# A change to a kernel

A Trainium2 kernel in Tile for eight cores. Each change is traced through the code before it is run; then its result is given, and at the end why.

## The inputs

From the reference program:

~~~python
kernel_name = 'mk_decoder_preln_d1_seqx_r4_874529'
~~~

The reference program's inputs, by name, type and shape, before any split over the cores:

~~~text
x: bfloat16 [2, 1024, 256]
ctx_1024: bfloat16 [2, 77, 256]
L0_attn_g1: bfloat16 [256]
L0_attn_Wq: bfloat16 [1024, 256]
L0_attn_Wkv: bfloat16 [128, 256]
L0_attn_Wout: bfloat16 [256, 1024]
L0_attn_g2: bfloat16 [256]
L0_xattn_W_q: bfloat16 [256, 256]
L0_xattn_b_q: bfloat16 [256]
L0_xattn_W_k: bfloat16 [256, 256]
L0_xattn_b_k: bfloat16 [256]
L0_xattn_W_v: bfloat16 [256, 256]
L0_xattn_b_v: bfloat16 [256]
L0_xattn_W_out: bfloat16 [256, 256]
L0_xattn_b_out: bfloat16 [256]
L0_ffn_w_router: bfloat16 [256, 4]
L0_ffn_w_v: bfloat16 [4, 256, 2048]
L0_ffn_w_proj: bfloat16 [4, 1024, 256]
~~~

## The kernel

This version passes the check below.

~~~python
import math
import concourse.bass as bass
import concourse.tile as tile
from concourse import masks, mybir
A = mybir.AluOpType
AF = mybir.ActivationFunctionType
BF = mybir.dt.bfloat16
F32 = mybir.dt.float32
X = mybir.AxisListType.X
EPS = 1e-5
def bc(ap, axis, n):
    sh = list(ap.shape)
    sh[axis] = n
    return ap.broadcast_to(sh)
def flat(ap):
    return ap.rearrange("p a b -> p (a b)")
def input_shard_spec():
    return {"x": ("core_a", None, None), "ctx_1024": ("core_a", None, None)}
def kernel(tc, ins, outs):
    nc = tc.nc
    out = outs[0]
    pid = nc.partition_id()
    j = nc.snap(pid % 4)
    x, ctx = ins["x"], ins["ctx_1024"]
    V, S, G, T = nc.vector, nc.scalar, nc.gpsimd, nc.tensor
    with tc.sbuf_pool(name="c", bufs=1) as c, tc.sbuf_pool(name="w", bufs=2) as w, \
            tc.psum_pool(name="ps", bufs=1) as ps:
        def bank(tag, dt=F32):
            n = 1024 if tag in "SV" else 512
            return ps.tile([128, n if dt == F32 else 2 * n], dt, name=tag, tag=tag, bufs=2 if tag == "S" else 1)
        S.preload_act_table_set("natural_log_exp_and_others")
        xo = c.tile([128, 2, 256], BF, name="xo")
        xk = c.tile([128, 8, 256], BF, name="xk")
        wq = c.tile([128, 8, 256], BF, name="wq")
        wkv = c.tile([128, 256], BF, name="wkv")
        g1 = c.tile([128, 2], BF, name="g1")
        xs = x[0].rearrange("(i j) d -> j i d", j=4)
        xsj = xs[bass.ds(j, 1)].rearrange("j (t p) d -> p (j t) d", p=128)
        xkv = x[0].rearrange("(k p) d -> p k d", p=128)
        sy = nc.sync
        nc.scalar.dma_start(out=wkv[:], in_=ins["L0_attn_Wkv"][:, :])
        nc.scalar.dma_start(out=wq[:], in_=ins["L0_attn_Wq"][:].rearrange("(m p) d -> p m d", p=128))
        sy.dma_start(out=xk[:, 0:4, :], in_=xkv[:, 0:4, :])
        sy.dma_start(out=xo[:], in_=xsj)
        sy.dma_start(out=g1[:], in_=ins["L0_attn_g1"][:].rearrange("(t p) -> p t", p=128))
        sy.dma_start(out=xk[:, 4:8, :], in_=xkv[:, 4:8, :])
        cx = c.tile([77, 256], BF, name="cx")
        sy.dma_start(out=cx[:], in_=ctx[0])
        wx = {}
        for n in ("k", "q", "v", "out"):
            wx[n] = c.tile([128, 2, 256], BF, name="wx" + n)
            sy.dma_start(out=wx[n][:], in_=ins["L0_xattn_W_" + n][:].rearrange("(t p) d -> p t d", p=128))
        wout = c.tile([128, 2, 1024], BF, name="wout")
        sy.dma_start(out=wout[:], in_=ins["L0_attn_Wout"][:].rearrange("(t p) d -> p t d", p=128))
        bq = c.tile([128, 2], BF, name="bq")
        sy.dma_start(out=bq[:], in_=ins["L0_xattn_b_q"][:].rearrange("(t p) -> p t", p=128))
        bk = c.tile([128, 2], BF, name="bk")
        sy.dma_start(out=bk[:], in_=ins["L0_xattn_b_k"][:].rearrange("(t p) -> p t", p=128))
        bvb = c.tile([77, 256], BF, name="bvb")
        sy.dma_start(out=bvb[:], in_=bc(ins["L0_xattn_b_v"][:].unsqueeze(0), 0, 77))
        g2b = c.tile([128, 256], BF, name="g2b")
        sy.dma_start(out=g2b[:], in_=bc(ins["L0_attn_g2"][:].unsqueeze(0), 0, 128))
        bob = c.tile([128, 256], BF, name="bob")
        sy.dma_start(out=bob[:], in_=bc(ins["L0_xattn_b_out"][:].unsqueeze(0), 0, 128))
        wr = c.tile([128, 2, 4], BF, name="wr")
        sy.dma_start(out=wr[:], in_=ins["L0_ffn_w_router"][:].rearrange("(t p) e -> p t e", p=128))
        wv, wp = [], []
        for e in range(4):
            t_ = c.tile([128, 2, 2048], BF, name=f"wv{e}")
            sy.dma_start(out=t_[:], in_=ins["L0_ffn_w_v"][e].rearrange("(t p) h -> p t h", p=128))
            wv.append(t_)
            t_ = c.tile([128, 8, 256], BF, name=f"wp{e}")
            sy.dma_start(out=t_[:], in_=ins["L0_ffn_w_proj"][e].rearrange("(t p) h -> p t h", p=128))
            wp.append(t_)
        zz = c.tile([128, 512], BF, name="zz")
        V.memset(zz[:], 0.0)
        pz = bank("Y")
        for _ in range(9):
            T.matmul(pz[:], lhsT=zz[:, 0:128], rhs=zz[:], start=True, stop=True)
        ident = c.tile([128, 128], BF, name="ident")
        masks.make_identity(nc, ident[:])
        epsb = c.tile([128, 1], F32, name="epsb")
        G.memset(epsb[:], EPS)
        eps2 = c.tile([128, 1], F32, name="eps2")
        G.memset(eps2[:], EPS * EPS)
        mhalf = c.tile([128, 1], F32, name="mhalf")
        G.memset(mhalf[:], -0.5)
        ln4 = c.tile([128, 1], F32, name="ln4")
        G.memset(ln4[:], math.log(4.0))
        tiny = c.tile([128, 1], F32, name="tiny")
        G.memset(tiny[:], 1e-37)
        B2 = c.tile([128, 128], BF, name="B2")
        G.memset(B2[:], 0.0)
        G.memset(B2[0:64, 0:64], 1.0)
        G.memset(B2[64:128, 64:128], 1.0)
        vaug = c.tile([128, 8, 65], BF, name="vaug")
        G.memset(vaug[:, :, 64:65], 1.0)
        jt = c.tile([128, 32], F32, name="jt")
        G.iota(jt[:], pattern=[[4, 32]], base=0, channel_multiplier=-1, allow_small_or_imprecise_dtypes=True)
        bm = c.tile([128, 8], BF, name="bm")
        G.memset(bm[:], 1.0)
        G.affine_select(out=bm[:], in_=bm[:], pattern=[[-16, 8]], compare_op=A.is_ge, fill=0.0, base=0, channel_multiplier=1)
        G.affine_select(out=bm[:], in_=bm[:], pattern=[[16, 8]], compare_op=A.is_ge, fill=0.0, base=15, channel_multiplier=-1)
        iota4 = c.tile([128, 4], F32, name="iota4")
        G.iota(iota4[:], pattern=[[1, 4]], base=0, channel_multiplier=0, allow_small_or_imprecise_dtypes=True)
        mask = c.tile([128, 32], BF, name="mask")
        thr = c.tile([128, 4, 32], F32, name="thr")
        for jj in range(4):
            V.tensor_scalar(thr[:, jj, :], jt[:], float(jj), 0.0, A.add, A.is_ge)
        V.tensor_copy(mask[:], flat(thr[:, bass.ds(j, 1), :]))
        ptiles = {}
        for d in range(4):
            ptiles[d] = [c.tile([128, 8, 128], BF, name=f"P{d}_{b}") for b in range(4 if d == 0 else 2)]
            for t_ in ptiles[d]:
                if d:
                    G.memset(t_[:, :, 0:32 * d], 0.0)
        lg = []
        for t in range(2):
            t_ = c.tile([128, 8], F32, name=f"lg{t}")
            G.memset(t_[:], -3.0e38)
            lg.append(t_)
        def stats(src_, mv):
            st = w.tile([128, 6], F32, name="st", bufs=4)
            V.bn_stats(st[:], src_)
            V.bn_aggr(mv, st[:])
        def rstd(dst, var):
            ve = w.tile([128, 1], F32, name="ve")
            V.tensor_scalar(ve[:], var, EPS, None, A.add)
            G.tensor_tensor(dst, ve[:], mhalf[:], A.pow)
        def cp(eng, d, s_):
            if eng is S:
                S.copy(d, s_)
            else:
                eng.tensor_copy(d, s_)
        mv = c.tile([128, 10, 2], F32, name="mv")
        rx = c.tile([128, 10], F32, name="rx")
        g1f = c.tile([128, 2], F32, name="g1f")
        xnT = c.tile([128, 2, 1024], BF, name="xnT")
        xoT = c.tile([128, 2, 256], BF, name="xoT")
        wkT = c.tile([128, 2, 2, 64], BF, name="wkT")
        wkvT = c.tile([128, 2, 128], BF, name="wkvT")
        wqT = c.tile([128, 2, 1024], BF, name="wqT")
        khT = c.tile([128, 1024], BF, name="khT")
        rk = c.tile([128, 8], F32, name="rk")
        qh = c.tile([128, 8, 256], BF, name="qh")
        woutT = c.tile([128, 8, 256], BF, name="woutT")
        def src(i):
            return xo[:, i, :] if i < 2 else xk[:, i - 2, :]
        def ln_group(grp, tag, eng):
            lo, hi = grp[0], grp[-1] + 1
            for i in grp:
                stats(src(i), mv[:, i, :])
            S.activation(rx[:, lo:hi], mv[:, lo:hi, 1], AF.Ln, bias=eps2[:], scale=1.0 + EPS)
            S.activation(rx[:, lo:hi], rx[:, lo:hi], AF.Exp, scale=-0.5)
            pt = bank(tag, BF)
            n_ = len(grp) * 128
            for k_, i in enumerate(grp):
                xn = w.tile([128, 256], BF, name="xn", bufs=4)
                V.tensor_scalar(xn[:], src(i), mv[:, i, 0:1], rx[:, i:i + 1], A.subtract, A.mult)
                for t in range(2):
                    o = t * n_ + k_ * 128
                    T.transpose(pt[:, o:o + 128], xn[:, t * 128:(t + 1) * 128], ident[:])
            d = xoT[:, :, lo * 128:hi * 128] if lo < 2 else xnT[:, :, (lo - 2) * 128:(hi - 2) * 128]
            cp(eng, d, pt[:, 0:2 * n_].rearrange("p (t q) -> p t q", t=2))
        def kv_group(grp, tk, tv):
            ksl = slice(grp * 512, (grp + 1) * 512)
            if tk == tv:
                b_ = bank(tk)
                pkT, pk = b_[:, 0:512], b_[:, 512:1024]
            else:
                pkT, pk = bank(tk)[:], bank(tv)[:]
            for n_ in range(4):
                kb = grp * 4 + n_
                for t in range(2):
                    T.matmul(pk[:, n_ * 128:(n_ + 1) * 128], lhsT=xnT[:, t, kb * 128:(kb + 1) * 128], rhs=wkvT[:, t, :],
                             start=(n_ == 0 and t == 0), stop=True, skip_group_check=True)
            for t in range(2):
                T.matmul(pkT, lhsT=wkT[:, t].rearrange("p a b -> p (a b)"), rhs=xnT[:, t, ksl], start=(t == 0), stop=(t == 1))
            pkv = pk.rearrange("p (n two d) -> p n two d", n=4, two=2)
            sq = w.tile([128, 4, 64], F32, name="sq")
            S.activation(sq[:], pkv[:, :, 0, :], AF.Square)
            S.copy(khT[:, ksl], pkT)
            rg = rk[:, grp * 4:grp * 4 + 4]
            V.tensor_reduce(rg, sq[:], X, A.add)
            V.tensor_scalar(rg, rg, 1e-24, None, A.max)
            S.activation(rg, rg, AF.Ln)
            S.activation(rg, rg, AF.Exp, scale=-0.5, bias=ln4[:])
            V.tensor_copy(vaug[:, grp * 4:grp * 4 + 4, 0:64], pkv[:, :, 1, :])
        def q_half(t, mh, tq, ssb):
            tok = slice(t * 128, (t + 1) * 128)
            pq = bank(tq)
            for m_ in range(4):
                m = mh * 4 + m_
                for tt in range(2):
                    T.matmul(pq[:, m_ * 128:(m_ + 1) * 128], lhsT=wqT[:, tt, m * 128:(m + 1) * 128],
                             rhs=xoT[:, tt, tok], start=(tt == 0 and m_ == 0), stop=True, skip_group_check=True)
            sq2 = w.tile([128, 512], BF, name="sq2")
            S.activation(sq2[:], pq[:, 0:512], AF.Square)
            T.matmul(ssb, lhsT=B2[:], rhs=sq2[:], start=True, stop=True)
            rq = w.tile([128, 512], F32, name="rq")
            S.activation(rq[:], ssb, AF.Ln, bias=tiny[:])
            S.activation(rq[:], rq[:], AF.Exp, scale=-0.5, bias=ln4[:])
            V.scalar_tensor_tensor(qh[:, mh * 4:mh * 4 + 4, tok], rq[:].rearrange("p (m q) -> p m q", m=4), 6.4e13,
                                   pq[:, 0:512].rearrange("p (m q) -> p m q", m=4), A.min, A.mult)
        V.tensor_copy(g1f[:], g1[:])
        ln_group((0,), "C", S)
        pw = bank("Y", BF)
        for t in range(2):
            T.transpose(pw[:, t * 128:(t + 1) * 128], wkv[:, t * 128:(t + 1) * 128], ident[:])
        for t in range(2):
            V.tensor_scalar(wkvT[:, t, :], pw[:, t * 128:(t + 1) * 128], g1f[:, t:t + 1], None, A.mult)
        for dup in range(2):
            G.tensor_copy(wkT[:, :, dup, :], wkvT[:, :, 0:64])
        ln_group((2, 3, 4, 5), "S", S)
        pw = bank("V", BF)
        for t in range(2):
            for m in range(8):
                T.transpose(pw[:, (t * 8 + m) * 128:(t * 8 + m + 1) * 128], wq[:, m, t * 128:(t + 1) * 128], ident[:])
            S.activation(wqT[:, t, :], pw[:, t * 1024:(t + 1) * 1024], AF.Copy, scale=g1f[:, t:t + 1])
        kv_group(0, "S", "S")
        ssb = bank("V")
        for mh in range(2):
            q_half(0, mh, "S", ssb[:, mh * 512:(mh + 1) * 512])
        cnt = {0: 0, 1: 0, 2: 0, 3: 0}
        def attention(t):
            on = c.tile([128, 16, 64], BF, name=f"on{t}")
            for mh in range(2):
                pv = bank("V")
                kbs = list(range(4 * t, 4 * t + 4)) + list(range(4 * t))
                for kb in kbs:
                    d = max(kb - 4 * t, 0)
                    lo = 32 * d
                    n_ = 128 - lo
                    sp = bank("S")
                    for par in range(2):
                        T.matmul(sp[:, par * 512:par * 512 + 4 * n_].rearrange("p (m q) -> p m q", m=4),
                                 lhsT=khT[par * 64:par * 64 + 64, kb * 128:(kb + 1) * 128],
                                 rhs=qh[par * 64:par * 64 + 64, mh * 4:mh * 4 + 4, t * 128 + lo:t * 128 + 128],
                                 start=True, stop=True)
                    P = ptiles[d][cnt[d] % len(ptiles[d])]
                    cnt[d] += 1
                    sv = sp[:].rearrange("p (a f) -> p a f", a=2)[:, :, 0:4 * n_]
                    S.activation(P[:, :, lo:128], sv if d == 0 else sv.rearrange("p a (m q) -> p a m q", m=4), AF.Exp,
                                 scale=rk[:, kb:kb + 1])
                    if kb >= 4 * t:
                        G.tensor_tensor(P[:, :, lo:lo + 32], P[:, :, lo:lo + 32], bc(mask[:].unsqueeze(1), 1, 8), A.mult)
                    for s_ in range(8):
                        o = (s_ // 4) * 512 + (s_ % 4) * 65
                        T.matmul(pv[:, o:o + 65], lhsT=P[:, s_, :], rhs=vaug[:, kb, :],
                                 start=(kb == kbs[0] and s_ % 4 == 0), stop=(kb == kbs[-1]), skip_group_check=True)
                pvv = pv[:].rearrange("p (a f) -> p a f", a=2)[:, :, 0:260].rearrange("p a (m d) -> p a m d", m=4)
                rl = w.tile([128, 2, 4], F32, name="rl")
                V.reciprocal(rl[:], pvv[:, :, :, 64])
                onv = on[:].rearrange("p (m a) d -> p a m d", a=2)
                for par in range(2):
                    V.tensor_tensor(onv[:, par, mh * 4:mh * 4 + 4, :], pvv[:, par, :, 0:64],
                                    bc(rl[:, par].unsqueeze(2), 2, 64), A.mult)
            return on
        ctxT = c.tile([128, 2, 77], BF, name="ctxT")
        kz = c.tile([128, 2, 8, 77], BF, name="kz")
        v2a = c.tile([77, 16, 17], BF, name="v2a")
        wT = {n: c.tile([128, 2, 256], BF, name="wT" + n) for n in ("k", "v", "q", "out")}
        def xprep():
            for a_ in ("k", "v"), ("q", "out"):
                pt = bank("Y", BF)
                for i_, n in enumerate(a_):
                    for t in range(2):
                        for o in range(2):
                            f = ((i_ * 2 + t) * 2 + o) * 128
                            T.transpose(pt[:, f:f + 128], wx[n][:, o, t * 128:(t + 1) * 128], ident[:])
                    V.tensor_copy(flat(wT[n][:]), pt[:, i_ * 512:(i_ + 1) * 512])
                if a_[0] == "k":
                    pt = bank("Y", BF)
                    for t in range(2):
                        T.transpose(pt[:, t * 128:t * 128 + 77], cx[:, t * 128:(t + 1) * 128], ident[:77, :77])
                    V.tensor_copy(ctxT[:], pt[:, 0:256].rearrange("p (t k) -> p t k", k=128)[:, :, 0:77])
                    pk = bank("Y")
                    for o in range(2):
                        for t in range(2):
                            T.matmul(pk[:, o * 77:(o + 1) * 77], lhsT=wT["k"][:, t, o * 128:(o + 1) * 128], rhs=ctxT[:, t, :],
                                     start=(o == 0 and t == 0), stop=True, skip_group_check=True)
                    for t in range(2):
                        T.matmul(pk[0:77, 256:512], lhsT=ctxT[:, t, :], rhs=wT["v"][:, t, :], start=False, stop=(t == 1),
                                 skip_group_check=True)
                    k2 = c.tile([128, 2, 77], BF, name="k2")
                    for o in range(2):
                        V.tensor_scalar(k2[:, o, :], pk[:, o * 77:(o + 1) * 77], bk[:, o:o + 1], None, A.add)
                    G.memset(v2a[:, :, 16:17], 1.0)
                    V.tensor_tensor(v2a[:, :, 0:16], pk[0:77, 256:512].rearrange("p (h d) -> p h d", d=16),
                                    bvb[:].rearrange("p (h d) -> p h d", d=16), A.add)
                    for o in range(2):
                        G.tensor_tensor(kz[:, o], bc(k2[:, o, :].unsqueeze(1), 1, 8), bc(bm[:].unsqueeze(2), 2, 77), A.mult)
            for h_ in range(2):
                pt = bank("Y", BF)
                for k_ in range(4):
                    for t in range(2):
                        f = (k_ * 2 + t) * 128
                        T.transpose(pt[:, f:f + 128], wout[:, t, (h_ * 4 + k_) * 128:(h_ * 4 + k_ + 1) * 128], ident[:])
                V.tensor_copy(flat(woutT[:, h_ * 4:h_ * 4 + 4, :]), pt[:])
        def ln_T(xsrc, dst):
            mvv = w.tile([128, 2], F32, name="mvv")
            stats(xsrc, mvv[:])
            r = w.tile([128, 1], F32, name="rr")
            rstd(r[:], mvv[:, 1:2])
            xn = w.tile([128, 256], BF, name="xn2")
            V.tensor_scalar(xn[:], xsrc, mvv[:, 0:1], r[:], A.subtract, A.mult)
            pt = bank("C", BF)
            for t in range(2):
                T.transpose(pt[:, t * 128:(t + 1) * 128], xn[:, t * 128:(t + 1) * 128], ident[:])
            V.tensor_copy(dst, pt[:, 0:256].rearrange("p (t q) -> p t q", t=2))
        x2 = c.tile([128, 2, 256], F32, name="x2")
        xnT3 = c.tile([128, 2, 2, 128], BF, name="xnT3")
        ohs = [c.tile([128, 4], F32, name=f"oh{t}") for t in range(2)]
        def chain(t, on):
            oT = w.tile([128, 8, 128], BF, name="oT")
            po = None
            for mh in range(2):
                pt = bank("CV"[mh], BF)
                for k_ in range(4):
                    kt = mh * 4 + k_
                    T.transpose(pt[:, k_ * 128:(k_ + 1) * 128], flat(on[:, 2 * kt:2 * kt + 2, :]), ident[:])
                V.tensor_copy(flat(oT[:, mh * 4:mh * 4 + 4, :]), pt[:, 0:512])
                if mh == 0:
                    po = bank("C")
                for k_ in range(4):
                    kt = mh * 4 + k_
                    T.matmul(po[:, 0:256], lhsT=oT[:, kt, :], rhs=woutT[:, kt, :], start=(kt == 0), stop=(kt == 7))
            mvv = w.tile([128, 2], F32, name="mvv")
            stats(po[:, 0:256], mvv[:])
            t1 = w.tile([128, 256], F32, name="t1")
            V.scalar_tensor_tensor(t1[:], po[:, 0:256], mvv[:, 0:1], g2b[:], A.subtract, A.mult)
            r = w.tile([128, 1], F32, name="rr")
            rstd(r[:], mvv[:, 1:2])
            x1 = w.tile([128, 256], F32, name="x1")
            V.scalar_tensor_tensor(x1[:], t1[:], r[:], xo[:, t, :], A.mult, A.add)
            x1b = w.tile([128, 256], F32, name="x1b")
            G.tensor_tensor(x1b[:], x1[:], bob[:], A.add)
            xnT2 = w.tile([128, 2, 128], BF, name="xnT2")
            ln_T(x1[:], xnT2[:])
            pq = bank("C")
            for o in range(2):
                for tt in range(2):
                    T.matmul(pq[:, o * 128:(o + 1) * 128], lhsT=wT["q"][:, tt, o * 128:(o + 1) * 128], rhs=xnT2[:, tt, :],
                             start=(o == 0 and tt == 0), stop=True, skip_group_check=True)
            q2T = w.tile([128, 2, 128], BF, name="q2T")
            for o in range(2):
                V.tensor_scalar(q2T[:, o, :], pq[:, o * 128:(o + 1) * 128], bq[:, o:o + 1], None, A.add)
            P2 = w.tile([77, 16, 128], BF, name="P2")
            g = 4 if t == 0 else 8
            for i_ in range(16 // g):
                sp = bank("YC"[i_ % 2] if t == 0 else "V")
                for h_ in range(g):
                    h = i_ * g + h_
                    T.matmul(sp[0:77, h_ * 128:(h_ + 1) * 128], lhsT=kz[:, h // 8, h % 8, :], rhs=q2T[:, h // 8, :],
                             start=(h_ % 4 == 0), stop=True, skip_group_check=True)
                S.activation(flat(P2[:, i_ * g:i_ * g + g, :]), sp[0:77, 0:g * 128], AF.Exp, scale=0.25)
            pv = bank("YC"[t])
            for h in range(16):
                T.matmul(pv[:, h * 17:(h + 1) * 17], lhsT=P2[:, h, :], rhs=v2a[:, h, :], start=(h == 0), stop=True,
                         skip_group_check=True)
            pvv = pv[:, 0:272].rearrange("p (h d) -> p h d", d=17)
            rl = w.tile([128, 16], F32, name="rl2")
            V.reciprocal(rl[:], pvv[:, :, 16])
            o2 = w.tile([128, 16, 16], BF, name="o2")
            V.tensor_tensor(o2[:], pvv[:, :, 0:16], bc(rl[:].unsqueeze(2), 2, 16), A.mult)
            o2T = w.tile([128, 2, 128], BF, name="o2T")
            pt = bank("C", BF)
            for q in range(2):
                T.transpose(pt[:, q * 128:(q + 1) * 128], flat(o2[:, 8 * q:8 * q + 8, :]), ident[:])
            V.tensor_copy(flat(o2T[:]), pt[:, 0:256])
            px = bank("C")
            for q in range(2):
                T.matmul(px[:, 0:256], lhsT=o2T[:, q, :], rhs=wT["out"][:, q, :], start=(q == 0), stop=(q == 1))
            V.tensor_tensor(x2[:, t, :], px[:, 0:256], x1b[:], A.add)
            ln_T(x2[:, t, :], xnT3[:, t])
            pl = bank("C")
            for tt in range(2):
                T.matmul(pl[:, 0:4], lhsT=xnT3[:, t, tt, :], rhs=wr[:, tt, :], start=(tt == 0), stop=(tt == 1))
            V.tensor_copy(lg[t][:, 0:4], pl[:, 0:4])
            mx = w.tile([128, 8], F32, name="mx")
            V.max(mx[:], lg[t][:])
            ix = w.tile([128, 8], mybir.dt.uint32, name="ix")
            V.max_index(ix[:], mx[:], lg[t][:])
            ixf = w.tile([128, 1], F32, name="ixf")
            V.tensor_copy(ixf[:], ix[:, 0:1])
            V.tensor_scalar(ohs[t][:], iota4[:], ixf[:], 0.5 if t == 0 else 1.0, A.is_equal, A.mult)
        y = c.tile([128, 2, 256], BF, name="y")
        def moe(t):
            tags = "SS" if t == 0 else "SSV"
            for e in range(4):
                hT = w.tile([128, 8, 128], BF, name="hT", bufs=3)
                for u in range(2):
                    pg = bank(tags[(2 * e + u) % len(tags)])
                    for half in range(2):
                        for n_ in range(4):
                            col = half * 1024 + (u * 4 + n_) * 128
                            for tt in range(2):
                                T.matmul(pg[:, half * 512 + n_ * 128:half * 512 + (n_ + 1) * 128],
                                         lhsT=wv[e][:, tt, col:col + 128], rhs=xnT3[:, t, tt, :],
                                         start=(n_ == 0 and tt == 0), stop=True, skip_group_check=True)
                    hv = flat(hT[:, u * 4:u * 4 + 4, :])
                    sg = w.tile([128, 512], BF, name="sg")
                    if t == 0:
                        th = w.tile([128, 512], BF, name="th")
                        S.activation(th[:], pg[:, 0:512], AF.Tanh, scale=0.5)
                        vb = w.tile([128, 512], BF, name="vb")
                        S.copy(vb[:], pg[:, 512:1024])
                        V.scalar_tensor_tensor(sg[:], th[:], 1.0, pg[:, 0:512], A.add, A.mult)
                        G.tensor_tensor(hv, vb[:], sg[:], A.mult)
                    else:
                        S.activation(sg[:], pg[:, 0:512], AF.Silu)
                        V.tensor_tensor(hv, pg[:, 512:1024], sg[:], A.mult)
                py = bank("Y")
                for k in range(8):
                    T.matmul(py[:, 0:256], lhsT=hT[:, k, :], rhs=wp[e][:, k, :], start=(k == 0), stop=(k == 7))
                V.scalar_tensor_tensor(y[:, t, :] if e == 3 else x2[:, t, :], py[:, 0:256], ohs[t][:, e:e + 1], x2[:, t, :],
                                       A.mult, A.add)
        on0 = attention(0)
        ln_group((1,), "C", V)
        ln_group((6, 7, 8, 9), "Y", V)
        kv_group(1, "C", "Y")
        for mh in range(2):
            ssb = bank("Y")
            q_half(1, mh, "C", ssb[:, 0:512])
        xprep()
        chain(0, on0)
        on1 = attention(1)
        chain(1, on1)
        moe(0)
        moe(1)
        every = c.tile([128, 8, 512], BF, name="every")
        with tc.collective(replica_groups=[list(range(8))], shared_outs=[every[:]], sems=1) as cc:
            (recv,) = cc.sems
            cc.remote_dma_broadcast_einops(every[:], flat(y[:]), remote_sem=recv, repeat="R p f -> S p R f")
            cc.wait_inc(recv, 16, acquire=[every[:]])
        ov = out[:].rearrange("b (t p j) d -> p b j t d", t=2, p=128, j=4)
        for b in range(2):
            for jj in range(4):
                nc.sync.dma_start(out=ov[:, b, jj], in_=every[:, b * 4 + jj, :].rearrange("p (t d) -> p t d", t=2))
~~~

## The check

Each version is built for the chip and then run in the instruction-level simulator with its race detector on. The run must end, and the outputs must be finite and agree with the reference within bounds. A version can fail by a data race, a semaphore race, a deadlock, NaN or inf, wrong values, a read of memory that it has not written, or a refusal by the build. The simulator fills memory that was never written with NaN and refuses most reads of bytes that still belong to an earlier tile. Tile gives a tile its slot at its first write; tiles of one tag take their slots in the order in which the code first writes them, while other ready work may be reordered; a deadlock over slots is found when the kernel is built.

## Change 1, to the kernel above

~~~diff
--- before.py
+++ after.py
@@ -38,11 +38,13 @@
         xsj = xs[bass.ds(j, 1)].rearrange("j (t p) d -> p (j t) d", p=128)
         xkv = x[0].rearrange("(k p) d -> p k d", p=128)
         sy = nc.sync
+        wqv = ins["L0_attn_Wq"][:].rearrange("(m p) d -> p m d", p=128)
+        nc.scalar.dma_start(out=xk[:, 0:4, :], in_=xkv[:, 0:4, :])
         nc.scalar.dma_start(out=wkv[:], in_=ins["L0_attn_Wkv"][:, :])
-        nc.scalar.dma_start(out=wq[:], in_=ins["L0_attn_Wq"][:].rearrange("(m p) d -> p m d", p=128))
-        sy.dma_start(out=xk[:, 0:4, :], in_=xkv[:, 0:4, :])
+        nc.scalar.dma_start(out=wq[:, 0:4, :], in_=wqv[:, 0:4, :])
         sy.dma_start(out=xo[:], in_=xsj)
         sy.dma_start(out=g1[:], in_=ins["L0_attn_g1"][:].rearrange("(t p) -> p t", p=128))
+        sy.dma_start(out=wq[:, 4:8, :], in_=wqv[:, 4:8, :])
         sy.dma_start(out=xk[:, 4:8, :], in_=xkv[:, 4:8, :])
         cx = c.tile([77, 256], BF, name="cx")
         sy.dma_start(out=cx[:], in_=ctx[0])
@@ -74,9 +76,10 @@
             wp.append(t_)
         zz = c.tile([128, 512], BF, name="zz")
         V.memset(zz[:], 0.0)
-        pz = bank("Y")
-        for _ in range(9):
-            T.matmul(pz[:], lhsT=zz[:, 0:128], rhs=zz[:], start=True, stop=True)
+        def idle(dst, n, cols=256):
+            for _ in range(n):
+                T.matmul(dst[:, 0:cols], lhsT=zz[:, 0:128], rhs=zz[:, 0:cols], start=True, stop=True)
+        idle(bank("Y"), 6, 512)
         ident = c.tile([128, 128], BF, name="ident")
         masks.make_identity(nc, ident[:])
         epsb = c.tile([128, 1], F32, name="epsb")
@@ -89,6 +92,14 @@
         G.memset(ln4[:], math.log(4.0))
         tiny = c.tile([128, 1], F32, name="tiny")
         G.memset(tiny[:], 1e-37)
+        sel = c.tile([128, 2], BF, name="sel")
+        G.memset(sel[:], 0.0)
+        G.memset(sel[0:64, 0:1], 1.0)
+        G.memset(sel[64:128, 1:2], 1.0)
+        E16 = c.tile([16, 1024], BF, name="E16")
+        G.memset(E16[:], 1.0)
+        G.affine_select(out=E16[:], in_=E16[:], pattern=[[1, 1024]], compare_op=A.is_ge, fill=0.0, base=0, channel_multiplier=-64)
+        G.affine_select(out=E16[:], in_=E16[:], pattern=[[-1, 1024]], compare_op=A.is_ge, fill=0.0, base=63, channel_multiplier=64)
         B2 = c.tile([128, 128], BF, name="B2")
         G.memset(B2[:], 0.0)
         G.memset(B2[0:64, 0:64], 1.0)
@@ -137,7 +148,6 @@
         g1f = c.tile([128, 2], F32, name="g1f")
         xnT = c.tile([128, 2, 1024], BF, name="xnT")
         xoT = c.tile([128, 2, 256], BF, name="xoT")
-        wkT = c.tile([128, 2, 2, 64], BF, name="wkT")
         wkvT = c.tile([128, 2, 128], BF, name="wkvT")
         wqT = c.tile([128, 2, 1024], BF, name="wqT")
         khT = c.tile([128, 1024], BF, name="khT")
@@ -146,10 +156,11 @@
         woutT = c.tile([128, 8, 256], BF, name="woutT")
         def src(i):
             return xo[:, i, :] if i < 2 else xk[:, i - 2, :]
+        def ln_stats(grp):
+            for i in grp:
+                stats(src(i), mv[:, i, :])
         def ln_group(grp, tag, eng):
             lo, hi = grp[0], grp[-1] + 1
-            for i in grp:
-                stats(src(i), mv[:, i, :])
             S.activation(rx[:, lo:hi], mv[:, lo:hi, 1], AF.Ln, bias=eps2[:], scale=1.0 + EPS)
             S.activation(rx[:, lo:hi], rx[:, lo:hi], AF.Exp, scale=-0.5)
             pt = bank(tag, BF)
@@ -162,30 +173,38 @@
                     T.transpose(pt[:, o:o + 128], xn[:, t * 128:(t + 1) * 128], ident[:])
             d = xoT[:, :, lo * 128:hi * 128] if lo < 2 else xnT[:, :, (lo - 2) * 128:(hi - 2) * 128]
             cp(eng, d, pt[:, 0:2 * n_].rearrange("p (t q) -> p t q", t=2))
-        def kv_group(grp, tk, tv):
-            ksl = slice(grp * 512, (grp + 1) * 512)
-            if tk == tv:
-                b_ = bank(tk)
-                pkT, pk = b_[:, 0:512], b_[:, 512:1024]
-            else:
-                pkT, pk = bank(tk)[:], bank(tv)[:]
+        def kv_group(grp, tv, tk, first):
+            pk = bank(tv)[:, 0:512]
             for n_ in range(4):
                 kb = grp * 4 + n_
                 for t in range(2):
                     T.matmul(pk[:, n_ * 128:(n_ + 1) * 128], lhsT=xnT[:, t, kb * 128:(kb + 1) * 128], rhs=wkvT[:, t, :],
                              start=(n_ == 0 and t == 0), stop=True, skip_group_check=True)
-            for t in range(2):
-                T.matmul(pkT, lhsT=wkT[:, t].rearrange("p a b -> p (a b)"), rhs=xnT[:, t, ksl], start=(t == 0), stop=(t == 1))
             pkv = pk.rearrange("p (n two d) -> p n two d", n=4, two=2)
             sq = w.tile([128, 4, 64], F32, name="sq")
-            S.activation(sq[:], pkv[:, :, 0, :], AF.Square)
-            S.copy(khT[:, ksl], pkT)
+            kh = w.tile([128, 4, 2, 64], BF, name="kh")
             rg = rk[:, grp * 4:grp * 4 + 4]
+            if first:
+                S.activation(sq[:], pkv[:, :, 0, :], AF.Square)
+            else:
+                V.tensor_copy(kh[:, :, 0, :], pkv[:, :, 0, :])
+                V.tensor_copy(vaug[:, grp * 4:grp * 4 + 4, 0:64], pkv[:, :, 1, :])
+                G.tensor_tensor(sq[:], kh[:, :, 0, :], kh[:, :, 0, :], A.mult)
             V.tensor_reduce(rg, sq[:], X, A.add)
             V.tensor_scalar(rg, rg, 1e-24, None, A.max)
             S.activation(rg, rg, AF.Ln)
             S.activation(rg, rg, AF.Exp, scale=-0.5, bias=ln4[:])
-            V.tensor_copy(vaug[:, grp * 4:grp * 4 + 4, 0:64], pkv[:, :, 1, :])
+            if first:
+                for dup in range(2):
+                    V.tensor_tensor(kh[:, :, dup, :], pkv[:, :, 0, :], bc(rg.unsqueeze(2), 2, 64), A.mult)
+                S.copy(vaug[:, grp * 4:grp * 4 + 4, 0:64], pkv[:, :, 1, :])
+            else:
+                G.tensor_tensor(kh[:, :, 1, :], kh[:, :, 0, :], bc(rg.unsqueeze(2), 2, 64), A.mult)
+                G.tensor_copy(kh[:, :, 0, :], kh[:, :, 1, :])
+            pt = bank(tk, BF)
+            for n_ in range(4):
+                T.transpose(pt[:, n_ * 128:(n_ + 1) * 128], flat(kh[:, n_]), ident[:])
+            cp(S if first else V, khT[:, grp * 512:(grp + 1) * 512], pt[:, 0:512])
         def q_half(t, mh, tq, ssb):
             tok = slice(t * 128, (t + 1) * 128)
             pq = bank(tq)
@@ -202,25 +221,66 @@
             S.activation(rq[:], rq[:], AF.Exp, scale=-0.5, bias=ln4[:])
             V.scalar_tensor_tensor(qh[:, mh * 4:mh * 4 + 4, tok], rq[:].rearrange("p (m q) -> p m q", m=4), 6.4e13,
                                    pq[:, 0:512].rearrange("p (m q) -> p m q", m=4), A.min, A.mult)
+        def q_late():
+            tok = slice(128, 256)
+            qr = w.tile([128, 8, 128], BF, name="qr")
+            ss = w.tile([128, 16], F32, name="ssq")
+            for mh in range(2):
+                pq = bank("CY"[mh])
+                for m_ in range(4):
+                    m = mh * 4 + m_
+                    for tt in range(2):
+                        T.matmul(pq[:, m_ * 128:(m_ + 1) * 128], lhsT=wqT[:, tt, m * 128:(m + 1) * 128],
+                                 rhs=xoT[:, tt, tok], start=(tt == 0 and m_ == 0), stop=True, skip_group_check=True)
+                V.tensor_copy(flat(qr[:, mh * 4:mh * 4 + 4, :]), pq[:])
+                sq2 = w.tile([128, 4, 128], BF, name="sq2")
+                G.tensor_tensor(sq2[:], qr[:, mh * 4:mh * 4 + 4, :], qr[:, mh * 4:mh * 4 + 4, :], A.mult)
+                pss = bank("CY"[mh])
+                for m_ in range(4):
+                    T.matmul(pss[:, 2 * m_:2 * m_ + 2], lhsT=sq2[:, m_, :], rhs=sel[:], start=(m_ == 0), stop=True,
+                             skip_group_check=True)
+                V.tensor_scalar(ss[:, mh * 8:mh * 8 + 8], pss[:, 0:8], 1e-24 / 256.0, None, A.max)
+            S.activation(ss[:], ss[:], AF.Ln)
+            rqb = w.tile([128, 16], BF, name="rqb")
+            S.activation(rqb[:], ss[:], AF.Exp, scale=-0.5, bias=ln4[:])
+            prt = bank("C", BF)
+            T.transpose(prt[0:16, 0:128], rqb[:], ident[:])
+            rT = w.tile([16, 128], BF, name="rT")
+            V.tensor_copy(rT[:], prt[0:16, 0:128])
+            for mh in range(2):
+                pr = bank("CY"[mh])
+                for m_ in range(4):
+                    m = mh * 4 + m_
+                    T.matmul(pr[:, m_ * 128:(m_ + 1) * 128], lhsT=E16[:, m * 128:(m + 1) * 128],
+                             rhs=rT[:], start=(m_ == 0), stop=True, skip_group_check=True)
+                V.tensor_tensor(qh[:, mh * 4:mh * 4 + 4, tok], pr[:].rearrange("p (m q) -> p m q", m=4),
+                                qr[:, mh * 4:mh * 4 + 4, :], A.mult)
+        ln_stats((2, 3, 4, 5))
+        ln_stats((0,))
+        ln_group((0,), "C", S)
         V.tensor_copy(g1f[:], g1[:])
-        ln_group((0,), "C", S)
         pw = bank("Y", BF)
         for t in range(2):
             T.transpose(pw[:, t * 128:(t + 1) * 128], wkv[:, t * 128:(t + 1) * 128], ident[:])
         for t in range(2):
             V.tensor_scalar(wkvT[:, t, :], pw[:, t * 128:(t + 1) * 128], g1f[:, t:t + 1], None, A.mult)
-        for dup in range(2):
-            G.tensor_copy(wkT[:, :, dup, :], wkvT[:, :, 0:64])
         ln_group((2, 3, 4, 5), "S", S)
         pw = bank("V", BF)
-        for t in range(2):
-            for m in range(8):
-                T.transpose(pw[:, (t * 8 + m) * 128:(t * 8 + m + 1) * 128], wq[:, m, t * 128:(t + 1) * 128], ident[:])
-            S.activation(wqT[:, t, :], pw[:, t * 1024:(t + 1) * 1024], AF.Copy, scale=g1f[:, t:t + 1])
-        kv_group(0, "S", "S")
+        for mh in range(2):
+            for t in range(2):
+                f = (mh * 2 + t) * 512
+                for m_ in range(4):
+                    T.transpose(pw[:, f + m_ * 128:f + (m_ + 1) * 128], wq[:, mh * 4 + m_, t * 128:(t + 1) * 128], ident[:])
+                if t == 0:
+                    S.activation(wqT[:, t, mh * 512:(mh + 1) * 512], pw[:, f:f + 512], AF.Copy, scale=g1f[:, t:t + 1])
+                else:
+                    V.tensor_scalar(wqT[:, t, mh * 512:(mh + 1) * 512], pw[:, f:f + 512], g1f[:, t:t + 1], None, A.mult)
+        idle(bank("Y"), 8)
+        kv_group(0, "S", "C", True)
         ssb = bank("V")
         for mh in range(2):
             q_half(0, mh, "S", ssb[:, mh * 512:(mh + 1) * 512])
+        idle(bank("Y"), 8)
         cnt = {0: 0, 1: 0, 2: 0, 3: 0}
         def attention(t):
             on = c.tile([128, 16, 64], BF, name=f"on{t}")
@@ -232,6 +292,7 @@
                     lo = 32 * d
                     n_ = 128 - lo
                     sp = bank("S")
+                    idle(sp, 1)
                     for par in range(2):
                         T.matmul(sp[:, par * 512:par * 512 + 4 * n_].rearrange("p (m q) -> p m q", m=4),
                                  lhsT=khT[par * 64:par * 64 + 64, kb * 128:(kb + 1) * 128],
@@ -240,8 +301,7 @@
                     P = ptiles[d][cnt[d] % len(ptiles[d])]
                     cnt[d] += 1
                     sv = sp[:].rearrange("p (a f) -> p a f", a=2)[:, :, 0:4 * n_]
-                    S.activation(P[:, :, lo:128], sv if d == 0 else sv.rearrange("p a (m q) -> p a m q", m=4), AF.Exp,
-                                 scale=rk[:, kb:kb + 1])
+                    S.activation(P[:, :, lo:128], sv if d == 0 else sv.rearrange("p a (m q) -> p a m q", m=4), AF.Exp)
                     if kb >= 4 * t:
                         G.tensor_tensor(P[:, :, lo:lo + 32], P[:, :, lo:lo + 32], bc(mask[:].unsqueeze(1), 1, 8), A.mult)
                     for s_ in range(8):
@@ -406,7 +466,9 @@
                         vb = w.tile([128, 512], BF, name="vb")
                         S.copy(vb[:], pg[:, 512:1024])
                         V.scalar_tensor_tensor(sg[:], th[:], 1.0, pg[:, 0:512], A.add, A.mult)
-                        G.tensor_tensor(hv, vb[:], sg[:], A.mult)
+                        for hf in range(2):
+                            hs = slice(hf * 256, hf * 256 + 256)
+                            G.tensor_tensor(hv[:, hs], vb[:, hs], sg[:, hs], A.mult)
                     else:
                         S.activation(sg[:], pg[:, 0:512], AF.Silu)
                         V.tensor_tensor(hv, pg[:, 512:1024], sg[:], A.mult)
@@ -416,12 +478,11 @@
                 V.scalar_tensor_tensor(y[:, t, :] if e == 3 else x2[:, t, :], py[:, 0:256], ohs[t][:, e:e + 1], x2[:, t, :],
                                        A.mult, A.add)
         on0 = attention(0)
+        ln_stats((1, 6, 7, 8, 9))
         ln_group((1,), "C", V)
         ln_group((6, 7, 8, 9), "Y", V)
-        kv_group(1, "C", "Y")
-        for mh in range(2):
-            ssb = bank("Y")
-            q_half(1, mh, "C", ssb[:, 0:512])
+        kv_group(1, "C", "Y", False)
+        q_late()
         xprep()
         chain(0, on0)
         on1 = attention(1)
~~~

### Trace

1. Hunks in order.
- Loads: `xk[:, 0:4, :]` moves to the scalar queue. `wq` is split into `[0:4]` (scalar) and `[4:8]` (sync).
- Warm-up becomes `idle(dst, n, cols)`, with 6 matmuls of 512 columns into a `Y` tile.
- New constants `sel` [128,2] and `E16` [16,1024]; `wkT` goes.
- `ln_stats` is split out of `ln_group`.
- `kv_group` computes only the token-major product, normalises into `kh`, and transposes into `khT`.
- `q_late` replaces `q_half(1, …)`.
- The `wq` transposes are regrouped by halves, and idle matmuls go into `Y`.
- Attention gets `idle(sp, 1)` and loses `scale=rk`.
- The MoE Pool multiply is cut in two, and the late calls are rearranged.

2. Loads. Wq has 1024 rows, so `wqv` is [128,8,256]. The halves 0:4 and 4:8 cover `wq`, and 0:4 plus 4:8 still cover `xk`. Each transpose reads `wq[:, mh * 4 + m_, …]`, which one of the two DMAs writes, and Tile tracks both.

3. PSUM space. `bank` is unchanged: `S` has two tiles of two banks, `V` has two banks, `C` and `Y` one each, so all eight are used. No tag is added. `pk = bank(tv)[:, 0:512]` fits an S tile as well as a C tile.

4. Idle matmuls. Does `idle(sp, 1)` leave something in the scores? It writes columns 0:256 with zeros, start and stop both true. Then par 0 writes from column 0 with `start=True`. The Trainium skill's PSUM page says that such a matmul clears the bank's bits and overwrites, and that matmuls complete in program order. So nothing is added to the scores. For d=3, n_=32, par 0 writes 0:128 only, and columns 128:256 hold zeros that `sv` (0:4*n_ = 128) does not read. The `Y` idle tiles are never read, and the next `Y` tile waits only for those matmuls. `zz` is set before the first idle call.

5. Layer-norm order. `ln_stats((2,3,4,5))` and `ln_stats((0,))` precede both first groups. `ln_stats((1, 6, 7, 8, 9))` precedes groups 1 and 6..9. Each `mv[:, lo:hi, 1]` read therefore has a writer: lo:hi is 0:1, 2:6, 1:2 and 6:10. `st` rotates over four slots and is consumed by the adjacent `bn_aggr`.

6. Wq regrouping. f runs 0, 512, 1024, 1536; the last transpose ends at column 2048, the width of a bf16 `V` tile. For mh=1, t=1, f=1536, columns go to `wqT[:, 1, 512:1024]` with `g1f[:, 1:2]`. Feature order is m*128+p as before. ScalarE and VectorE now read quarters of one bank while TensorE writes others; does anything order them? Tile serialises two engines' accesses to one bank within a tensor, so no collision is left.

7. `kv_group(0, "S", "C", True)`. `pk` holds four blocks of [64 k | 64 v] per token block. The Square reads k into fp32 `sq`, the reduction gives rg [128,4], and Ln/Exp give 4/||k||. Both `dup` copies multiply k by rg; one input is PSUM and one SBUF, which VectorE allows. `flat(kh[:, n_])` is [128,128]; its transpose puts feature dup*64+d on partitions, with tokens along columns. That is the layout `wkT` made by doubling k, so `khT[par * 64:par * 64 + 64, …]` is right. The four transposes fill 0:512 of the bf16 C tile and the copy takes 0:512. Dropping `scale=rk` matches the factor now in `khT`, including ln4.

8. `kv_group(1, "C", "Y", False)`. VectorE moves k and v out of PSUM, and Pool touches only `kh`, `sq` and `rg`, all SBUF. Could `kh[:, :, 0, :]` be overwritten before its square and product are taken? Both readers are earlier Pool instructions on the same partitions, and Tile tracks the write-after-read. Half 1 is written from half 0, then copied back to half 0, so both halves end normalised. PSUM order: `ln_group((1,), "C")` is copied out before `pk`, and the `Y` group's tile before the transposes.

9. `q_late`, sums. For mh=0, `pq` (C) is copied into `qr[:, 0:4]`; the next C tile `pss` waits for that copy, which waits on nothing later. `sq2` [128,4,128] bf16 has the size of the [128,512] tile of that tag. Each matmul has lhsT [128 features, 128 tokens] and rhs `sel` [128,2], giving tokens by two heads at 2m_:2m_+2. The first has start true and clears the bank's bits, so the later three overwrite old `pq` data. The final `ss` column is mh*8+2m_+a = 2m+a. mh=1 does the same in Y with columns 8:16. All 16 columns are written before Ln.

10. `q_late`, scales. `rqb` [128,16] transposes through the 128x128 identity into `prt[0:16, 0:128]`, bf16 like its input. `E16[h, col]` survives where col-64h >= 0 and 63-col+64h >= 0, which is one run of 64 per head. Middle trip m=3: columns 384:512 select heads 6 and 7, matching 2m+a. K is 16 on both operands, starting at partition 0. The last, m=7, ends at column 1024. `pr` then multiplies `qr`, one PSUM operand only. The floor 1e-24/256 gives 4/sqrt = 6.4e13, the old cap. Ln sees positive values.

11. Precision. `rqb` is bf16, so a head's logits shift by at most about 0.2 to 0.4 percent, of magnitudes bounded by 16. That is of the order of the bf16 rounding already present in `qh` and `khT`, small beside a loose bf16 bound, though the printed check gives no number.

12. Slots. Tag S: `ln_group` tile, kv `pk`, `pq` for mh 0, `pq` for mh 1. The last needs `pk` released, whose readers (`kh` products, vaug copy) depend on rg alone. In `q_late`, the C and Y tiles alternate with each predecessor read before its successor's first write. `prt` needs `pss` C read and `rqb`, both upstream. No wait points forward.

13. Space. New growth is E16 2 KiB, `qr` 4 KiB, `kh` 2 KiB and under 1.5 KiB of small tiles, less `wkT`. The whole is near 190 KB of about 208 KiB usable, so well over 5 KiB remains.

14. MoE. `hv[:, hs]` for hs 0:256 and 256:512 covers all 512 columns, bf16 in SBUF on Pool. `sel` and `E16` are filled by Pool before use, and the affine selects stay on the same 16 partitions.

15. Weighing. No fault is found. The riskiest new access is the late-query scale through `E16` and `rT`, closed by `lhsT=E16[:, m * 128:(m + 1) * 128]` matching the `ss` column 2m+a. The residual doubt is accuracy from the bf16 scale and an unseen builder rule. The forecast is a pass.

Verdict before the run: it passes the check (chance of passing: 89 in 100).

### Result

The version passed the check.

## Why change 1 passed

A near version read memory that it had not written, or went out of bounds:

~~~text
concourse.bass_interp.WorkerFailure: Worker process crashed during simulation: 1 (exit code 1), 2 (exit code 1), 3 (exit code 1), 4 (exit code 1), 5 (exit code 1), 6 (exit code 1), 7 (exit code 1), 8 (exit code 1)
Worker 1 raised RuntimeError: Attempt to read data for psum tensor V_422 (id: 13) accessed memory that's potentially conflicting with
- V_367 (line 30, id: 9)
(The other workers' errors are in this exception's `raised`, and on stderr.)
~~~

From that version to this one:

~~~diff
--- before.py
+++ after.py
@@ -293,4 +293,5 @@
                     n_ = 128 - lo
                     sp = bank("S")
+                    idle(sp, 1)
                     for par in range(2):
                         T.matmul(sp[:, par * 512:par * 512 + 4 * n_].rearrange("p (m q) -> p m q", m=4),
@@ -298,5 +299,4 @@
                                  rhs=qh[par * 64:par * 64 + 64, mh * 4:mh * 4 + 4, t * 128 + lo:t * 128 + 128],
                                  start=True, stop=True)
-                    T.matmul(pv[:, 260:512], lhsT=zz[:, 0:128], rhs=zz[:, 0:252], start=False, stop=False, skip_group_check=True)
                     P = ptiles[d][cnt[d] % len(ptiles[d])]
                     cnt[d] += 1
~~~

The most exposed new access is the filler matmul inside the attention loop. This version puts it in the scores tile: `idle(sp, 1)` writes `dst[:, 0:cols]`, 256 columns, with `start=True, stop=True`. As the first write of that S tile it overwrites and does not read. The par 0 matmul then starts at column 0, also with `start=True`, and replaces every column that `sv` takes of that bank; par 1 writes the other. With d=3 it writes 0:128, and the leftover zeros in 128:256 are not read.

The near version instead had `T.matmul(pv[:, 260:512], …, start=False, …)`, placed before the loop that holds `start=(kb == kbs[0] and s_ % 4 == 0)`. On the first key block the new V tile's first access was therefore an accumulating one. By the Trainium skill's PSUM page, a matmul without `first_mm` adds where the written bit is set. An add reads the old bytes.

The message says this of V_422 against V_367, both of tag V: likely a `pv`, and the V tile before it, such as `ssb`. With that line gone, the first write to `pv` is the `start=True` matmul at column 0, and s_=4 does the same for the second bank. The rule comes from the skill page and the message. The filler added zeros to columns that `pvv` (0:260) leaves out, so numeric harm on a chip is unlikely; not run.

The trace in hindsight. The forecast was right. Step 4 decided it: it asked whether the filler reaches the scores and closed it with `start=True`.

Step 6 is false in "read quarters of one bank": `pw` holds 2048 bf16 columns, 4 KiB, which is two banks, so each 512-column part is half a bank. The ordering conclusion still holds.

Step 12 is false in "depend on rg alone": with `first`, the Square and the `S.copy` into `vaug` read `pk` without `rg`, and the Square comes before `rg`. No wait points forward even so.

The pass settles the open doubts of steps 11 and 15 in the simulator: the bf16 scale in `rqb` stays within bounds, and the builder refuses nothing.

To carry over. When filler matmuls are added to a PSUM tile, check that the tile's first access in each bank and quadrant has `start=True`. Where the written bit is set, a filler with `start=False` placed ahead of it reads what the slot's earlier tile left.
